# Output store path made uniform over all eight blocks of a tile, and the weight-rounding helper given an explicit slot argument

A Trainium2 kernel in raw Bass, reviewed for correctness before it was run.

## The reference

~~~python
import numpy as np
import jax
import jax.numpy as jnp
def _softmax(x, axis=-1):
    return jax.nn.softmax(x, axis=axis)
def _gelu(x):
    return jax.nn.gelu(x, approximate=True)
def _silu(x):
    return jax.nn.silu(x)
def _sigmoid(x):
    return jax.nn.sigmoid(x)
def _layernorm(x, axis=-1, eps=1e-05):
    m = jnp.mean(x, axis=axis, keepdims=True)
    v = jnp.var(x, axis=axis, keepdims=True)
    return (x - m) / jnp.sqrt(v + eps)
def _scatter_add(tgt, idx, src, axis=0):
    return tgt.at[idx].add(src)
def _segment_sum(src, seg, n):
    return jax.ops.segment_sum(src, seg, n)
kernel_name = 'mk_adaln_ffn_d1_seqx_r4_2dda2a'
def setup_inputs(seed: int=0):
    np.random.seed(seed)
    _w = jnp.asarray
    def _rec_inputs():
        import jax
        import jax.numpy as jnp
        _rk = jax.random.key(seed)
        x = -0.000125 + 0.9999 * jax.random.normal(jax.random.fold_in(_rk, 1), (32, 64, 1024), jnp.float32)
        _lenS = 64 - jax.random.randint(jax.random.fold_in(_rk, 7), (32,), 0, max(1, 64 // 4) + 1, jnp.int32)
        _lenS2 = 64 - jax.random.randint(jax.random.fold_in(_rk, 8), (32,), 0, max(1, 64 // 4) + 1, jnp.int32)
        itok_B_0_7 = jax.random.randint(jax.random.fold_in(_rk, 11), (32,), 0, 8, jnp.int32)
        return (x, itok_B_0_7)
    x, itok_B_0_7 = _rec_inputs()
    def _L0_cond_setup():
        import jax, jax.numpy as jnp
        import numpy as np
        TOP_K = 2
        LANG_BIAS = 5.0
        SCALING = 32.0 / 16.0
        LANGUAGE_PAD_ID = -1
        key = jax.random.key(seed)
        ks = jax.random.split(key, 6)
        B, T, D, O, E, R = (4, 512, 1024, 1024, 8, 16)
        x = jax.random.normal(ks[0], (B, T, D), dtype=jnp.float32)
        language_ids = jax.random.randint(ks[1], (B,), 0, E).astype(jnp.int64)
        W = jax.random.normal(ks[2], (O, D), dtype=jnp.float32) * (1.0 / np.sqrt(D))
        Wr = jax.random.normal(ks[3], (E, D), dtype=jnp.float32) * (1.0 / np.sqrt(D))
        A = jax.random.normal(ks[4], (E, R, D), dtype=jnp.float32) * (1.0 / np.sqrt(D))
        Bm = jax.random.normal(ks[5], (O, R), dtype=jnp.float32) * 0.0
        Bm = jnp.broadcast_to(Bm, (E, O, R)) + jax.random.normal(ks[5], (E, O, R), dtype=jnp.float32) * 0.02
        return {'x': x, 'language_ids': language_ids, 'W': W, 'Wr': Wr, 'A': A, 'B': Bm}
    _L0_cond_all = _L0_cond_setup()
    _L0_cond_in = {k: v for k, v in _L0_cond_all.items() if k in ('W', 'Wr', 'A', 'B')}
    del _L0_cond_all
    def _L0_ffn_setup():
        import jax, jax.numpy as jnp
        import numpy as np
        B_, S, D_IN, D_OUT = (4, 512, 1024, 1024)
        N, RANK, ALPHA = (8, 16, 32)
        SCALE = ALPHA / RANK
        key = jax.random.key(seed)
        kx, ka, kb, kw, kbias = jax.random.split(key, 5)
        x = jax.random.normal(kx, (B_, S, D_IN), dtype=jnp.float32)
        lora_A = jax.random.normal(ka, (N, RANK, D_IN), dtype=jnp.float32) * (1.0 / np.sqrt(D_IN))
        lora_B = jax.random.normal(kb, (N, D_OUT, RANK), dtype=jnp.float32) * (1.0 / np.sqrt(RANK))
        W = jax.random.normal(kw, (D_OUT, D_IN), dtype=jnp.float32) * (1.0 / np.sqrt(D_IN))
        bias = jax.random.normal(kbias, (D_OUT,), dtype=jnp.float32) * 0.01
        lora_weights = jnp.full((N,), 1.0 / N, dtype=jnp.float32)
        return {'x': x, 'lora_A': lora_A, 'lora_B': lora_B, 'W': W, 'bias': bias, 'lora_weights': lora_weights}
    _L0_ffn_all = _L0_ffn_setup()
    _L0_ffn_in = {k: v for k, v in _L0_ffn_all.items() if k in ('lora_A', 'lora_B', 'W', 'bias', 'lora_weights')}
    del _L0_ffn_all
    return {'x': x, 'itok_B_0_7': itok_B_0_7, 'L0_cond_W': _L0_cond_in['W'], 'L0_cond_Wr': _L0_cond_in['Wr'], 'L0_cond_A': _L0_cond_in['A'], 'L0_cond_B': _L0_cond_in['B'], 'L0_ffn_lora_A': _L0_ffn_in['lora_A'], 'L0_ffn_lora_B': _L0_ffn_in['lora_B'], 'L0_ffn_W': _L0_ffn_in['W'], 'L0_ffn_bias': _L0_ffn_in['bias'], 'L0_ffn_lora_weights': _L0_ffn_in['lora_weights']}
def reference(x, itok_B_0_7, L0_cond_W, L0_cond_Wr, L0_cond_A, L0_cond_B, L0_ffn_lora_A, L0_ffn_lora_B, L0_ffn_W, L0_ffn_bias, L0_ffn_lora_weights):
    import jax
    import jax.numpy as jnp
    def _L0_cond_ref(x, language_ids, W, Wr, A, B):
        import jax, jax.numpy as jnp
        import numpy as np
        TOP_K = 2
        LANG_BIAS = 5.0
        SCALING = 32.0 / 16.0
        LANGUAGE_PAD_ID = -1
        base = jnp.einsum('btd,od->bto', x, W)
        E = Wr.shape[0]
        logits = jnp.einsum('btd,ed->bte', x.astype(jnp.float32), Wr.astype(jnp.float32))
        expert_targets = language_ids
        valid = expert_targets >= 0
        tgt = jnp.where(valid, expert_targets, 0)
        bias = jax.nn.one_hot(tgt, E, dtype=logits.dtype) * LANG_BIAS
        bias = jnp.where(valid[:, None], bias, 0.0)
        logits = logits + bias[:, None, :]
        topw, topi = jax.lax.top_k(logits, TOP_K)
        weights = jax.nn.softmax(topw, axis=-1)
        gates = jnp.sum(jax.nn.one_hot(topi, E, dtype=weights.dtype) * weights[..., None], axis=-2)
        gates = gates.astype(x.dtype)
        h = jnp.einsum('btd,erd->bter', x, A)
        lora_out = jnp.einsum('bter,bte,eor->bto', h, gates, B)
        return base + SCALING * lora_out
    def _L0_ffn_ref(x, lora_A, lora_B, W, bias, lora_weights):
        import jax, jax.numpy as jnp
        import numpy as np
        B_, S, D_IN, D_OUT = (4, 512, 1024, 1024)
        N, RANK, ALPHA = (8, 16, 32)
        SCALE = ALPHA / RANK
        h = jnp.einsum('bsd,nrd->nbsr', x, lora_A)
        coef = (SCALE * lora_weights)[:, None, None]
        lora_out = jnp.einsum('nbsr,nor->bso', h, lora_B * coef)
        base = jnp.einsum('bsd,od->bso', x, W) + bias
        return base + lora_out
    x = x + _L0_ffn_ref(_L0_cond_ref(x, itok_B_0_7, L0_cond_W, L0_cond_Wr, L0_cond_A, L0_cond_B), L0_ffn_lora_A, L0_ffn_lora_B, L0_ffn_W, L0_ffn_bias, L0_ffn_lora_weights)
    return x
_drawn_inputs = setup_inputs
def setup_inputs(seed=0):
    import zlib
    import numpy as np
    out = dict(_drawn_inputs(seed))
    spreads = {'L0_ffn_lora_weights': (0.125, 0.2)}
    factors = {'L0_cond_Wr': 4.778, 'L0_ffn_bias': 8.0}
    for name, (base, spread) in spreads.items():
        noise = np.random.default_rng([zlib.crc32(name.encode()), seed]).standard_normal(out[name].shape)
        drawn = base * np.exp(spread * noise) if base else spread * noise
        out[name] = jnp.asarray(drawn.astype(out[name].dtype))
    for name, factor in factors.items():
        out[name] = (out[name] * factor).astype(out[name].dtype)
    return out
~~~

## The kernel before

This version passed the check below.

~~~python
import concourse.bass as bass
from concourse import mybir
from contextlib import ExitStack
ROWS, D = 2048, 1024
P = 128
KD = D // P
E, R = 8, 16
ER = E * R
HALF = 512
NH = D // HALF
TILE = 512
TILES = ROWS // TILE
SUBS = TILE // P
SEQ = 64
KM = KD + 1
GROUP = 3
GROUPS = KM // GROUP
HR = ER + E
LANG_BIAS = 5.0
SCALING = 2.0
BELOW = -3.0e38
RAW = 4
STAGES = 4
M_BANKS = 6
C_BANK = [6, 7, 4, 5]
T_BANK = 6
FT_BANK = [4, 5, 6, 7, 1, 2, 3, 4, 5, 6, 7, 1, 4, 5, 6, 7]
M_BANK0 = [0, 2, 1]
WARM_UP = 8
PIECES = [("F00", 0), ("W0", 1), ("F01", 2), ("F02", 3), ("F03", 0), ("W1", 1), ("W2", 2),
          ("F10", 3), ("F11", 0), ("F12", 1), ("F13", 2), ("A", 3)]
X_SLOT = [3, 0, 1, 2]
def adaln_ffn(nc, x, ids, w_blocks, wr, a, lora_a, lora_b, ffn_w, bias, lora_weights, out):
    f32, f32r, i32 = mybir.dt.float32, mybir.dt.float32r, mybir.dt.int32
    ALU = mybir.AluOpType
    ACT = mybir.ActivationFunctionType
    AX = mybir.AxisListType
    slot_of, loaded = {}, {}
    fills = [0] * RAW
    for name, slot in PIECES:
        fills[slot] += 1
        slot_of[name], loaded[name] = slot, 16 * fills[slot]
    FILLS_X = [fills[s] + (GROUPS - 1) * (s < GROUP) for s in X_SLOT]
    M_BLOCKS = KM * NH
    STORED = [16 * (KD // STAGES + (s == STAGES - 1)) for s in range(STAGES)]
    ctx = ExitStack()
    with ctx:
        def sb(name, shape, dt=f32):
            return ctx.enter_context(nc.sbuf_tensor(name, shape, dt))
        def sem(name):
            return ctx.enter_context(nc.semaphore(name))
        raw = sb("raw", [P, RAW, 1024])
        m_hi = sb("m_hi", [P, KM, D], f32r)
        m_lo = sb("m_lo", [P, KM, D], f32r)
        fx_hi = sb("fx_hi", [P, 2, KD, 512], f32r)
        fx_lo = sb("fx_lo", [P, 2, KD, 512], f32r)
        w_hi = sb("w_hi", [P, GROUP, KD, P], f32r)
        w_lo = sb("w_lo", [P, GROUP, KD, P], f32r)
        aw = sb("aw", [P, KD, 2 * HR], f32r)
        wr_raw = sb("wr_raw", [P, KD, E])
        g_hi = sb("g_hi", [P, TILE], f32r)
        g_lo = sb("g_lo", [P, TILE], f32r)
        stage = sb("stage", [P, STAGES, TILE])
        h_part = sb("h_part", [P, SUBS, HR])
        hl = sb("hl", [P, SUBS, HR])
        gh = sb("gh", [P, SUBS, ER])
        ident = sb("ident", [P, P])
        coef = sb("coef", [P, 1])
        bias_col = sb("bias_col", [P, KD])
        ids_raw = sb("ids_raw", [P, ROWS // P], i32)
        ids_rank = sb("ids_rank", [P, ROWS // P])
        rank = sb("rank", [P, ROWS // P, E])
        lang = sb("lang", [P, ROWS // P, E])
        logits = sb("logits", [P, SUBS, E])
        rest = sb("rest", [P, SUBS, E])
        hit = sb("hit", [P, 2, SUBS, E])
        score = sb("score", [P, 2, SUBS, E])
        best = sb("best", [P, 2, SUBS])
        top = sb("top", [P, 2, SUBS])
        first = sb("first", [P, SUBS, E])
        second = sb("second", [P, SUBS, E])
        gap = sb("gap", [P, SUBS])
        expo = sb("expo", [P, SUBS])
        denom = sb("denom", [P, SUBS])
        inv = sb("inv", [P, SUBS])
        weight = sb("weight", [P, 2, SUBS])
        part = sb("part", [P, 2, SUBS, E])
        gates = sb("gates", [P, SUBS, E])
        ps = ctx.enter_context(nc.psum_tensor("ps", [P, 8, 512], f32))
        af_hi, af_lo = m_hi[:, KM - 1, :], m_lo[:, KM - 1, :]
        bf_hi, bf_lo = m_hi[:, KM - 2, :], m_lo[:, KM - 2, :]
        AF_STAGE, BF_STAGE = [0, 2], [1, 3]
        halves = [slice(h * HALF, (h + 1) * HALF) for h in range(NH)]
        raw_loaded = [sem(f"raw_loaded{s}") for s in range(RAW)]
        af_loaded = [sem(f"af_loaded{h}") for h in range(NH)]
        bf_loaded = [sem(f"bf_loaded{h}") for h in range(NH)]
        coef_loaded = sem("coef_loaded")
        wr_loaded = sem("wr_loaded")
        ids_loaded = sem("ids_loaded")
        bias_loaded = sem("bias_loaded")
        af_hi_done, af_lo_done = sem("af_hi_done"), sem("af_lo_done")
        bf_hi_done, bf_lo_done = sem("bf_hi_done"), sem("bf_lo_done")
        ft_hi_done = sem("ft_hi_done")
        ft0_even_lo = sem("ft0_even_lo")
        ft0_odd_lo = sem("ft0_odd_lo")
        ft1_lo = sem("ft1_lo")
        w_hi_done, w_lo_done = sem("w_hi_done"), sem("w_lo_done")
        w_front_lo = sem("w_front_lo")
        aw_hi_done, aw_lo_done = sem("aw_hi_done"), sem("aw_lo_done")
        x_hi_done, x_lo_done = sem("x_hi_done"), sem("x_lo_done")
        ft_product = sem("ft_product")
        ft_added = sem("ft_added")
        m_product = sem("m_product")
        m_hi_done = sem("m_hi_done")
        bank_read = sem("bank_read")
        ident_zero = sem("ident_zero")
        ident_ready = sem("ident_ready")
        rank_ready = sem("rank_ready")
        ids_ready = sem("ids_ready")
        lang_hit = sem("lang_hit")
        lang_ready = sem("lang_ready")
        h_product = sem("h_product")
        h_part_read = sem("h_part_read")
        hl_ready = sem("hl_ready")
        logits_ready = sem("logits_ready")
        top_ready = [sem(f"top_ready{i}") for i in range(2)]
        hit_ready = [sem(f"hit_ready{i}") for i in range(2)]
        score_ready = [sem(f"score_ready{i}") for i in range(2)]
        best_ready = [sem(f"best_ready{i}") for i in range(2)]
        chosen = [sem(f"chosen{i}") for i in range(2)]
        rest_ready = sem("rest_ready")
        gap_ready = sem("gap_ready")
        expo_ready = sem("expo_ready")
        denom_ready = sem("denom_ready")
        inv_ready = sem("inv_ready")
        weight_ready = [sem(f"weight_ready{i}") for i in range(2)]
        part_ready = sem("part_ready")
        gates_ready = sem("gates_ready")
        gh_ready = sem("gh_ready")
        g_turned = sem("g_turned")
        g_hi_done = sem("g_hi_done")
        g_lo_done = sem("g_lo_done")
        out_product = sem("out_product")
        x_staged = sem("x_staged")
        half_staged = sem("half_staged")
        stage_free = [sem(f"stage_free{s}") for s in range(STAGES)]
        block = ctx.enter_context(nc.Block())
        @block.sync
        def _(sp):
            dram = {"A": a} | {f"W{d}": w_blocks[d] for d in range(GROUP)}
            dram |= {f"F{h}{q}": ffn_w[h, q] for h in range(NH) for q in range(KD // 2)}
            def load_low_rank(h):
                sp.dma_start(stage[:, AF_STAGE[h], :], lora_a[:, halves[h]]).then_inc(af_loaded[h], 16)
                sp.dma_start(stage[:, BF_STAGE[h], :], lora_b[:, halves[h]]).then_inc(bf_loaded[h], 16)
                if h == 0:
                    sp.dma_start(coef[:, :], lora_weights.rearrange("(e a) -> e a", a=1)
                                 .unsqueeze(1).to_broadcast([E, R, 1])).then_inc(coef_loaded, 16)
            ended = {"F03": [(ft0_even_lo, 1), (ft0_odd_lo, 1)], "W1": [(w_lo_done, 1), (w_front_lo, 1)],
                     "W2": [(ft0_even_lo, 2), (ft0_odd_lo, 2)], "F10": [(ft0_even_lo, 3), (ft0_odd_lo, 3)],
                     "F11": [(ft0_even_lo, 4), (ft0_odd_lo, 4)], "F12": [(w_lo_done, 2), (w_front_lo, 2)], "F13": [(w_lo_done, 3)],
                     "A": [(ft1_lo, 2)]}
            load_low_rank(0)
            for name, slot in PIECES:
                for s, count in ended.get(name, []):
                    sp.wait_ge(s, count)
                sp.dma_start(raw[:, slot, :], dram[name]).then_inc(raw_loaded[slot], 16)
                if name == "F00":
                    load_low_rank(1)
            sp.dma_start(wr_raw[:, :, :], wr).then_inc(wr_loaded, 16)
            for b in range(P // SEQ):
                sp.dma_start(ids_raw[SEQ * b:SEQ * (b + 1), :], ids[b, :].partition_broadcast(SEQ))\
                  .then_inc(ids_loaded, 16)
            sp.dma_start(bias_col[:, :], bias).then_inc(bias_loaded, 16)
            for d in range(GROUP, KM):
                if d < 2 * GROUP:
                    sp.wait_ge(ft1_lo, 2 * (d - GROUP) + 4)
                else:
                    sp.wait_ge(w_lo_done, d - GROUP + 1)
                sp.dma_start(raw[:, d % GROUP, :], w_blocks[d]).then_inc(raw_loaded[d % GROUP], 16)
            def load_x(t, used):
                for i in range(4):
                    sp.wait_ge(*used(i))
                    sp.dma_start(raw[:, X_SLOT[i], :], x[bass.ds(4 * t + i, 1), :, :]
                                 .rearrange("a p n -> (a p) n")).then_inc(raw_loaded[X_SLOT[i]], 16)
            def store(t):
                for ob in range(KD):
                    dst = out[bass.ds(KD * t + ob, 1), :, :].rearrange("a p n -> (a p) n")
                    cols = slice(0, TILE)
                    if ob == KD - 1:
                        sp.wait_ge(half_staged, t + 1)
                        sp.dma_start(dst[:, 0:TILE // 2], stage[:, ob % STAGES, 0:TILE // 2])\
                          .then_inc(stage_free[ob % STAGES], 16)
                        cols = slice(TILE // 2, TILE)
                    sp.wait_ge(bank_read, M_BLOCKS + KD * t + ob + 1)
                    sp.dma_start(dst[:, cols], stage[:, ob % STAGES, cols]).then_inc(stage_free[ob % STAGES], 16)
            load_x(0, lambda i: (aw_lo_done, 2) if i == 0 else (w_lo_done, KM - GROUP + i))
            with sp.Fori(0, TILES - 1) as t:
                load_x(t + 1, lambda i: (x_lo_done, 4 * t + i + 1))
                store(t)
            store(TILES - 1)
            for s in range(STAGES):
                sp.wait_ge(stage_free[s], 16 + STORED[s] * TILES)
        @block.scalar
        def _(act):
            def hi_af(h):
                act.wait_ge(af_loaded[h], 16)
                nc.scalar.activation(af_hi[:, halves[h]], stage[:, AF_STAGE[h], :], ACT.Copy).then_inc(af_hi_done, 1)
            def hi_bf(h):
                act.wait_ge(coef_loaded, 16)
                act.wait_ge(bf_loaded[h], 16)
                nc.scalar.activation(bf_hi[:, halves[h]], stage[:, BF_STAGE[h], :], ACT.Copy, scale=coef[:, 0:1])\
                  .then_inc(bf_hi_done, 1)
            def hi_ft(h, *chunks):
                for c in chunks:
                    half = halves[c % 2]
                    act.wait_ge(ft_added, KD * h + c + 1)
                    nc.scalar.activation(fx_hi[:, h, c, :], raw[:, slot_of[f"F{h}{c // 2}"], half],
                                         ACT.Copy).then_inc(ft_hi_done, 1)
            def hi_w(j, count):
                act.wait_ge(raw_loaded[slot_of[f"W{j}"] if isinstance(count, str) else j],
                            loaded[count] if isinstance(count, str) else count)
                nc.scalar.activation(w_hi[:, j, :, :].rearrange("p c n -> p (c n)"),
                                     raw[:, slot_of[f"W{j}"] if isinstance(count, str) else j, :],
                                     ACT.Copy).then_inc(w_hi_done, 1)
            def hi_m(n, d, h, b):
                act.wait_ge(m_product, n + 1)
                nc.scalar.activation(m_hi[:, bass.ds(d, 1), h * HALF:(h + 1) * HALF].rearrange("p a n -> p (a n)"),
                                     ps[:, b, :], ACT.Copy).then_inc(m_hi_done, 1)
            def hi_x(t, i, parity):
                act.wait_ge(raw_loaded[X_SLOT[i]], 16 * FILLS_X[i] + 16 * (t + 1))
                dst = fx_hi[:, bass.ds(parity, 1), 2 * i:2 * i + 2, :].rearrange("p a c n -> p (a c n)")
                nc.scalar.activation(dst, raw[:, X_SLOT[i], :], ACT.Copy).then_inc(x_hi_done, 1)
            hi_af(0)
            hi_bf(0)
            hi_af(1)
            hi_ft(0, 0, 1)
            hi_bf(1)
            hi_w(0, "W0")
            hi_ft(0, 2, 3, 4, 5, 6, 7)
            hi_w(1, "W1")
            hi_w(2, "W2")
            hi_m(0, 0, 0, M_BANK0[0])
            hi_ft(1, 0, 1, 2, 3)
            hi_m(1, 1, 0, M_BANK0[1])
            hi_ft(1, 4, 5, 6, 7)
            hi_m(2, 2, 0, M_BANK0[2])
            act.wait_ge(raw_loaded[slot_of["A"]], loaded["A"])
            nc.scalar.activation(aw[:, :, 0:ER], raw[:, slot_of["A"], :].rearrange("p (c n) -> p c n", c=KD),
                                 ACT.Copy).then_inc(aw_hi_done, 1)
            act.wait_ge(wr_loaded, 16)
            nc.scalar.activation(aw[:, :, ER:HR], wr_raw[:, :, :], ACT.Copy).then_inc(aw_hi_done, 1)
            with act.Fori(1, GROUPS) as g:
                for j in range(GROUP):
                    hi_m(2 * GROUP * g - GROUP + j, GROUP * (g - 1) + j, 1, GROUP + j)
                    hi_w(j, 16 * fills[j] + 16 * g)
                for j in range(GROUP):
                    hi_m(2 * GROUP * g + j, GROUP * g + j, 0, j)
            for j in range(GROUP):
                for i in ((0, 1), (2,), (3,))[j]:
                    hi_x(0, i, 0)
                hi_m(M_BLOCKS - GROUP + j, KM - GROUP + j, 1, GROUP + j)
            def window(t):
                for s in range(SUBS):
                    act.wait_ge(h_product, SUBS * t + s + 1)
                    nc.scalar.activation(h_part[:, s, :], ps[:, C_BANK[s], HR:2 * HR], ACT.Copy)\
                      .then_inc(h_part_read, 1)
                act.wait_ge(gap_ready, t + 1)
                nc.scalar.activation(expo[:, :], gap[:, :], ACT.Exp).then_inc(expo_ready, 1)
                act.wait_ge(g_turned, t + 1)
                nc.scalar.activation(g_hi[:, :], ps[:, T_BANK, :], ACT.Copy).then_inc(g_hi_done, 1)
            with act.Fori(0, TILES - 1) as t:
                window(t)
                for i in range(4):
                    hi_x(t + 1, i, (t + 1) % 2)
            window(TILES - 1)
        @block.gpsimd
        def _(pool):
            def lo(dst, src, hi, hi_ready, count, done):
                pool.wait_ge(hi_ready, count)
                nc.gpsimd.tensor_tensor(dst, src, hi.bitcast(f32), ALU.subtract).then_inc(done, 1)
            def lo_ft(h, c, done):
                lo(fx_lo[:, h, c, :], raw[:, slot_of[f"F{h}{c // 2}"], halves[c % 2]], fx_hi[:, h, c, :],
                   ft_hi_done, KD * h + c + 1, done)
            def lo_w(j, slot, count, start=0):
                lo(w_lo[:, j, start:, :].rearrange("p c n -> p (c n)"), raw[:, slot, start * P:],
                   w_hi[:, j, start:, :].rearrange("p c n -> p (c n)"), w_hi_done, count, w_lo_done)
            for s in range(STAGES):
                pool.sem_inc(stage_free[s], 16)
            nc.gpsimd.memset(ident[:, :], 0.0).then_inc(ident_zero, 1)
            pool.wait_ge(ident_zero, 1)
            nc.gpsimd.affine_select(out=ident[:, :], in_=ident[:, :], compare_op=ALU.not_equal, fill=1.0,
                                    base=0, pattern=[[-1, P]], channel_multiplier=1).then_inc(ident_ready, 1)
            lo_ft(0, 0, ft0_even_lo)
            lo_w(0, slot_of["W0"], 1, start=KD // 2)
            for c in (2, 4, 6):
                lo_ft(0, c, ft0_even_lo)
            lo_w(1, slot_of["W1"], 2, start=KD // 2)
            lo_w(2, slot_of["W2"], 3)
            for c in range(KD):
                lo_ft(1, c, ft1_lo)
            lo(aw[:, :, HR:HR + ER], raw[:, slot_of["A"], :].rearrange("p (c n) -> p c n", c=KD), aw[:, :, 0:ER],
               aw_hi_done, 1, aw_lo_done)
            lo(aw[:, :, HR + ER:2 * HR], wr_raw[:, :, :], aw[:, :, ER:HR], aw_hi_done, 2, aw_lo_done)
            with pool.Fori(1, GROUPS) as g:
                for j in range(GROUP):
                    lo_w(j, j, GROUP * g + j + 1)
            with pool.Fori(0, TILES // 2) as pair:
                for par in range(2):
                    t = 2 * pair + par
                    for i in range(4):
                        lo(fx_lo[:, par, 2 * i:2 * i + 2, :].rearrange("p c n -> p (c n)"), raw[:, X_SLOT[i], :],
                           fx_hi[:, par, 2 * i:2 * i + 2, :].rearrange("p c n -> p (c n)"),
                           x_hi_done, 4 * t + i + 1, x_lo_done)
                    pool.wait_ge(x_lo_done, 4 * t + 4)
                    for ob in range(KD):
                        pool.wait_ge(stage_free[ob % STAGES], STORED[ob % STAGES] * t + 16 * (ob // STAGES + 1))
                        nc.gpsimd.tensor_tensor(stage[:, ob % STAGES, :], fx_hi[:, par, ob, :].bitcast(f32),
                                                fx_lo[:, par, ob, :].bitcast(f32), ALU.add).then_inc(x_staged, 1)
        @block.vector
        def _(dve):
            mult, add, eq = ALU.mult, ALU.add, ALU.is_equal
            def lo_af(h):
                dve.wait_ge(af_hi_done, h + 1)
                nc.vector.tensor_tensor(af_lo[:, halves[h]], stage[:, AF_STAGE[h], :],
                                        af_hi[:, halves[h]].bitcast(f32), ALU.subtract).then_inc(af_lo_done, 1)
            def lo_bf(h):
                dve.wait_ge(bf_hi_done, h + 1)
                nc.vector.scalar_tensor_tensor(out=bf_lo[:, halves[h]], in0=stage[:, BF_STAGE[h], :],
                                               scalar=coef[:, 0:1], in1=bf_hi[:, halves[h]].bitcast(f32),
                                               op0=mult, op1=ALU.subtract).then_inc(bf_lo_done, 1)
            def add_ft(h, *chunks):
                for c in chunks:
                    piece = f"F{h}{c // 2}"
                    half = raw[:, slot_of[piece], halves[c % 2]]
                    dve.wait_ge(raw_loaded[slot_of[piece]], loaded[piece])
                    dve.wait_ge(ft_product, KD * h + c + 1)
                    nc.vector.scalar_tensor_tensor(out=half, in0=ps[:, FT_BANK[KD * h + c], :], scalar=SCALING,
                                                   in1=half, op0=mult, op1=add).then_inc(ft_added, 1)
            def lo_ft0(c):
                dve.wait_ge(ft_hi_done, c + 1)
                nc.vector.tensor_tensor(fx_lo[:, 0, c, :], raw[:, slot_of[f"F0{c // 2}"], halves[c % 2]],
                                        fx_hi[:, 0, c, :].bitcast(f32), ALU.subtract).then_inc(ft0_odd_lo, 1)
            def lo_w_front(j):
                dve.wait_ge(w_hi_done, j + 1)
                nc.vector.tensor_tensor(w_lo[:, j, 0:KD // 2, :].rearrange("p c n -> p (c n)"),
                                        raw[:, slot_of[f"W{j}"], 0:KD // 2 * P],
                                        w_hi[:, j, 0:KD // 2, :].rearrange("p c n -> p (c n)").bitcast(f32),
                                        ALU.subtract).then_inc(w_front_lo, 1)
            def lo_m(n, d, h, b):
                cols = m_hi[:, bass.ds(d, 1), h * HALF:(h + 1) * HALF].rearrange("p a n -> p (a n)")
                dst = m_lo[:, bass.ds(d, 1), h * HALF:(h + 1) * HALF].rearrange("p a n -> p (a n)")
                dve.wait_ge(m_hi_done, n + 1)
                nc.vector.tensor_tensor(dst, ps[:, b, :], cols.bitcast(f32), ALU.subtract).then_inc(bank_read, 1)
            lo_af(0)
            lo_bf(0)
            add_ft(0, 0, 1)
            lo_af(1)
            lo_ft0(1)
            lo_bf(1)
            add_ft(0, 2, 3)
            lo_w_front(0)
            add_ft(0, 4)
            lo_ft0(3)
            add_ft(0, 5, 6)
            lo_ft0(5)
            add_ft(0, 7)
            lo_ft0(7)
            lo_w_front(1)
            lo_m(0, 0, 0, M_BANK0[0])
            add_ft(1, 0, 1, 2, 3)
            lo_m(1, 1, 0, M_BANK0[1])
            add_ft(1, 4, 5, 6, 7)
            lo_m(2, 2, 0, M_BANK0[2])
            for e in range(E):
                ins = nc.vector.memset(rank[:, :, e:e + 1], float(E - e))
            ins.then_inc(rank_ready, 1)
            dve.wait_ge(ids_loaded, 16 * P // SEQ)
            nc.vector.tensor_scalar(ids_rank[:, :], ids_raw[:, :], -1.0, float(E), mult, add).then_inc(ids_ready, 1)
            dve.wait_ge(rank_ready, 1)
            dve.wait_ge(ids_ready, 1)
            nc.vector.tensor_tensor(lang[:, :, :], rank[:, :, :],
                                    ids_rank[:, :].unsqueeze(2).to_broadcast([P, ROWS // P, E]), eq)\
              .then_inc(lang_hit, 1)
            dve.wait_ge(lang_hit, 1)
            nc.vector.tensor_scalar(lang[:, :, :], lang[:, :, :], LANG_BIAS, None, mult).then_inc(lang_ready, 1)
            with dve.Fori(1, GROUPS) as g:
                for j in range(GROUP):
                    lo_m(2 * GROUP * g - GROUP + j, GROUP * (g - 1) + j, 1, GROUP + j)
                for j in range(GROUP):
                    lo_m(2 * GROUP * g + j, GROUP * g + j, 0, j)
            for j in range(GROUP):
                lo_m(M_BLOCKS - GROUP + j, KM - GROUP + j, 1, GROUP + j)
            dve.wait_ge(lang_ready, 1)
            dve.wait_ge(bias_loaded, 16)
            def spread(v):
                return v.unsqueeze(2).to_broadcast([P, SUBS, E])
            def choose(t, i, src):
                nc.vector.tensor_reduce(top[:, i, :], src[:, :, :], AX.X, ALU.max).then_inc(top_ready[i], 1)
                dve.wait_ge(top_ready[i], t + 1)
                nc.vector.tensor_tensor(hit[:, i, :, :], src[:, :, :], spread(top[:, i, :]), eq)\
                  .then_inc(hit_ready[i], 1)
                dve.wait_ge(hit_ready[i], t + 1)
                nc.vector.tensor_tensor(score[:, i, :, :], hit[:, i, :, :], rank[:, 0:SUBS, :], mult)\
                  .then_inc(score_ready[i], 1)
                dve.wait_ge(score_ready[i], t + 1)
                nc.vector.tensor_reduce(best[:, i, :], score[:, i, :, :], AX.X, ALU.max).then_inc(best_ready[i], 1)
                dve.wait_ge(best_ready[i], t + 1)
                nc.vector.tensor_tensor((first, second)[i][:, :, :], score[:, i, :, :], spread(best[:, i, :]), eq)\
                  .then_inc(chosen[i], 1)
                dve.wait_ge(chosen[i], t + 1)
            def window(t):
                for s in range(SUBS):
                    dve.wait_ge(h_part_read, SUBS * t + s + 1)
                    nc.vector.tensor_tensor(hl[:, s, :], ps[:, C_BANK[s], 0:HR], h_part[:, s, :], add)\
                      .then_inc(hl_ready, 1)
                dve.wait_ge(hl_ready, SUBS * t + SUBS)
                nc.vector.tensor_tensor(logits[:, :, :], hl[:, :, ER:HR], lang[:, bass.ds(SUBS * t, SUBS), :], add)\
                  .then_inc(logits_ready, 1)
                dve.wait_ge(logits_ready, t + 1)
                choose(t, 0, logits)
                nc.vector.scalar_tensor_tensor(out=rest[:, :, :], in0=first[:, :, :], scalar=BELOW,
                                               in1=logits[:, :, :], op0=mult, op1=add).then_inc(rest_ready, 1)
                dve.wait_ge(rest_ready, t + 1)
                choose(t, 1, rest)
                nc.vector.tensor_tensor(gap[:, :], top[:, 1, :], top[:, 0, :], ALU.subtract).then_inc(gap_ready, 1)
                dve.wait_ge(expo_ready, t + 1)
                nc.vector.tensor_scalar(denom[:, :], expo[:, :], 1.0, None, add).then_inc(denom_ready, 1)
                dve.wait_ge(denom_ready, t + 1)
                nc.vector.reciprocal(inv[:, :], denom[:, :]).then_inc(inv_ready, 1)
                dve.wait_ge(inv_ready, t + 1)
                nc.vector.tensor_scalar(weight[:, 0, :], inv[:, :], SCALING, None, mult).then_inc(weight_ready[0], 1)
                dve.wait_ge(weight_ready[0], t + 1)
                nc.vector.tensor_tensor(weight[:, 1, :], expo[:, :], weight[:, 0, :], mult)\
                  .then_inc(weight_ready[1], 1)
                dve.wait_ge(weight_ready[1], t + 1)
                for i in range(2):
                    ins = nc.vector.tensor_tensor(part[:, i, :, :], (first, second)[i][:, :, :],
                                                  spread(weight[:, i, :]), mult)
                ins.then_inc(part_ready, 1)
                dve.wait_ge(part_ready, t + 1)
                nc.vector.tensor_tensor(gates[:, :, :], part[:, 0, :, :], part[:, 1, :, :], add)\
                  .then_inc(gates_ready, 1)
                dve.wait_ge(gates_ready, t + 1)
                for s in range(SUBS):
                    ins = nc.vector.tensor_tensor(
                        gh[:, s, :].rearrange("p (e r) -> p e r", r=R),
                        hl[:, s, 0:ER].rearrange("p (e r) -> p e r", r=R),
                        gates[:, s, :].unsqueeze(2).to_broadcast([P, E, R]), mult)
                ins.then_inc(gh_ready, 1)
                dve.wait_ge(g_hi_done, t + 1)
                nc.vector.tensor_tensor(g_lo[:, :], ps[:, T_BANK, :], g_hi[:, :].bitcast(f32), ALU.subtract)\
                  .then_inc(g_lo_done, 1)
                for ob in range(KD):
                    dve.wait_ge(out_product, KD * t + ob + 1)
                    dve.wait_ge(x_staged, KD * t + ob + 1)
                    for part_of in ((slice(0, TILE),), (slice(0, TILE // 2), slice(TILE // 2, TILE)))[ob == KD - 1]:
                        st = stage[:, ob % STAGES, part_of]
                        nc.vector.scalar_tensor_tensor(
                            out=st, in0=ps[:, ob % 4, part_of], scalar=bias_col[:, ob:ob + 1], in1=st, op0=add,
                            op1=add).then_inc(bank_read if part_of.stop == TILE else half_staged, 1)
            with dve.Fori(0, TILES) as t:
                window(t)
        @block.tensor
        def _(pe):
            def ft(h, *chunks):
                for c in chunks:
                    n = KD * h + c
                    before = [m for m in range(n) if FT_BANK[m] == FT_BANK[n]]
                    if before:
                        pe.wait_ge(ft_added, before[-1] + 1)
                    cols, dst = slice(c * P, (c + 1) * P), ps[:, FT_BANK[n], :]
                    pe.wait_ge(bf_hi_done, h + 1)
                    pe.wait_ge(af_hi_done, c // 4 + 1)
                    nc.tensor.matmul(dst, af_hi[:, cols], bf_hi[:, halves[h]], start=True, stop=False)
                    pe.wait_ge(af_lo_done, c // 4 + 1)
                    nc.tensor.matmul(dst, af_lo[:, cols], bf_hi[:, halves[h]], start=False, stop=False)
                    pe.wait_ge(bf_lo_done, h + 1)
                    nc.tensor.matmul(dst, af_hi[:, cols], bf_lo[:, halves[h]], start=False, stop=True)\
                      .then_inc(ft_product, 1)
            def m_block(j, h, b, arriving=False, two_makers=False):
                for c in range(KD):
                    if arriving and h == 0:
                        if c in (2, 4):
                            ft(1, c // 2 + 1)
                        pe.wait_ge(ft_hi_done, c + 1)
                    if h == 0 and two_makers and c % (KD // 2) == 0:
                        pe.wait_ge(w_lo_done if c else w_front_lo, j + 1)
                    if arriving and h == 1:
                        pe.wait_ge(ft1_lo, c + 1)
                    nc.tensor.matmul(ps[:, b, :], w_lo[:, j, c, :], fx_hi[:, h, c, :], start=(c == 0), stop=False)
                    if arriving and h == 0:
                        pe.wait_ge(ft0_odd_lo if c % 2 else ft0_even_lo, c // 2 + 1)
                    nc.tensor.matmul(ps[:, b, :], w_hi[:, j, c, :], fx_lo[:, h, c, :], start=False, stop=False)
                for c in range(KD):
                    ins = nc.tensor.matmul(ps[:, b, :], w_hi[:, j, c, :], fx_hi[:, h, c, :],
                                           start=False, stop=(c == KD - 1))
                ins.then_inc(m_product, 1)
            pe.wait_ge(ident_ready, 1)
            for _ in range(WARM_UP):
                nc.tensor.matmul(ps[:, 7, 0:P], ident[:, :], ident[:, :], start=True, stop=True)
            ft(0, *range(KD))
            ft(1, 0, 1)
            m_block(0, 0, M_BANK0[0], arriving=True, two_makers=True)
            pe.wait_ge(ft_added, KD)
            m_block(1, 0, M_BANK0[1], two_makers=True)
            ft(1, *range(4, KD))
            pe.wait_ge(ft_added, KD + 4)
            pe.wait_ge(w_lo_done, 3)
            m_block(2, 0, M_BANK0[2])
            pe.wait_ge(ft_added, NH * KD)
            for j in range(GROUP):
                m_block(j, 1, GROUP + j, arriving=(j == 0))
            with pe.Fori(1, GROUPS) as g:
                for h in range(NH):
                    for j in range(GROUP):
                        if h == 0:
                            pe.wait_ge(w_lo_done, GROUP * g + j + 1)
                        pe.wait_ge(bank_read, 2 * GROUP * g + GROUP * h + j - 2)
                        m_block(j, h, GROUP * h + j)
            def h_and_logits(t, par, n):
                s, c, low = n // (2 * KD), n // 2 % KD, n % 2
                rows, dst = slice(s * P, (s + 1) * P), ps[:, C_BANK[s], 0:2 * HR]
                if s == 2 and n % (2 * KD) == 0:
                    pe.wait_ge(bank_read, M_BLOCKS)
                if not low:
                    nc.tensor.matmul(dst, fx_hi[:, par, c, rows], aw[:, c, :], start=(c == 0), stop=False)
                    return
                ins = nc.tensor.matmul(dst[:, HR:2 * HR], fx_lo[:, par, c, rows], aw[:, c, 0:HR],
                                       start=False, stop=(c == KD - 1))
                if c == KD - 1:
                    ins.then_inc(h_product, 1)
            def features(t, ob, par):
                cols, dst = slice(ob * P, (ob + 1) * P), ps[:, ob % 4, :]
                pe.wait_ge(bank_read, M_BLOCKS - 3 + KD * t + ob)
                products = [(low, high, c) for c in range(KD) for low, high in ((m_lo, fx_hi), (m_hi, fx_lo))]
                products += [(m_hi, fx_hi, c) for c in range(KD)]
                for i, (m, fx, c) in enumerate(products):
                    nc.tensor.matmul(dst, m[:, c, cols], fx[:, par, c, :], start=(i == 0), stop=False)
                    if ob == 0:
                        for n in range(SUBS * 2 * KD * i // len(products), SUBS * 2 * KD * (i + 1) // len(products)):
                            h_and_logits(t, par, n)
            def turn(t):
                pe.wait_ge(gh_ready, t + 1)
                for s in range(SUBS):
                    ins = nc.tensor.transpose(ps[:, T_BANK, s * P:(s + 1) * P], gh[:, s, :], ident[:, :])
                ins.then_inc(g_turned, 1)
            def ranks(ob):
                cols, dst = slice(ob * P, (ob + 1) * P), ps[:, ob % 4, :]
                nc.tensor.matmul(dst, m_lo[:, KD, cols], g_hi[:, :], start=False, stop=False)
                nc.tensor.matmul(dst, m_hi[:, KD, cols], g_lo[:, :], start=False, stop=False)
                nc.tensor.matmul(dst, m_hi[:, KD, cols], g_hi[:, :], start=False, stop=True)\
                  .then_inc(out_product, 1)
            pe.wait_ge(aw_lo_done, 2)
            with pe.Fori(0, TILES // 2) as pair:
                for par in range(2):
                    t = 2 * pair + par
                    pe.wait_ge(x_lo_done, 4 * t + 4)
                    for ob in range(KD):
                        features(t, ob, par)
                        if ob == 2:
                            turn(t)
                        if ob == 3:
                            pe.wait_ge(g_lo_done, t + 1)
                            for n in range(3):
                                ranks(n)
                        if ob >= 3:
                            ranks(ob)
def kernel(x, itok_B_0_7, L0_cond_W, L0_cond_Wr, L0_cond_A, L0_cond_B, L0_ffn_lora_A, L0_ffn_lora_B, L0_ffn_W,
           L0_ffn_bias, L0_ffn_lora_weights):
    import numpy as np
    import concourse.bacc as bacc
    from concourse.bass_utils import run_bass_kernel_spmd
    n = np.asarray
    xt = n(x).reshape(TILES, TILE, KD // 2, 2, P).transpose(0, 2, 4, 3, 1).reshape(-1, P, 1024)
    w = n(L0_cond_W).reshape(KD, P, KD, P).transpose(2, 1, 0, 3).reshape(KD, P, 1024)
    b = n(L0_cond_B).transpose(1, 0, 2).reshape(KD, P, ER).transpose(1, 0, 2).reshape(1, P, 1024)
    arrays = {
        "x": xt,
        "ids": n(itok_B_0_7).reshape(-1, P // SEQ).T,
        "w_blocks": np.concatenate([w, b]),
        "wr": n(L0_cond_Wr).reshape(E, KD, P).transpose(2, 1, 0),
        "a": n(L0_cond_A).reshape(ER, KD, P).transpose(2, 1, 0).reshape(P, 1024),
        "lora_a": n(L0_ffn_lora_A).reshape(ER, D),
        "lora_b": n(L0_ffn_lora_B).transpose(0, 2, 1).reshape(ER, D),
        "ffn_w": n(L0_ffn_W).reshape(NH, HALF, KD // 2, 2, P).transpose(0, 2, 4, 3, 1).reshape(NH, KD // 2, P, 1024),
        "bias": n(L0_ffn_bias).reshape(KD, P).T,
        "lora_weights": n(L0_ffn_lora_weights),
    }
    nc = bacc.Bacc("TRN2", target_bir_lowering=False, num_devices=1)
    args, given = [], {}
    for name, v in arrays.items():
        v = np.ascontiguousarray(v)
        given[f"in_{name}"] = v
        args.append(nc.dram_tensor(f"in_{name}", v.shape, mybir.dt.from_np(v.dtype), kind="ExternalInput").ap())
    args.append(nc.dram_tensor("out_t", (TILES * KD, P, TILE), mybir.dt.float32, kind="ExternalOutput").ap())
    adaln_ffn(nc, *args)
    got = run_bass_kernel_spmd(nc, [given], core_ids=[0]).results[0]["out_t"]
    return got.reshape(TILES, KD, P, TILE).transpose(0, 3, 1, 2).reshape(n(x).shape)
~~~

## The change

The last output block of each tile used to be finished and stored in two halves, with a semaphore and a per-slot count table kept only for that case. This version finishes and stores every block in one piece, so all four stage slots share the same arithmetic: two stores of 16 per tile. `hi_w` now takes its raw slot and its wait count as plain arguments instead of deciding from the type of `count`. The arithmetic of the kernel is meant to stay the same.

~~~diff
--- before.py
+++ after.py
@@ -41,9 +41,8 @@
         fills[slot] += 1
         slot_of[name], loaded[name] = slot, 16 * fills[slot]
     FILLS_X = [fills[s] + (GROUPS - 1) * (s < GROUP) for s in X_SLOT]
     M_BLOCKS = KM * NH
-    STORED = [16 * (KD // STAGES + (s == STAGES - 1)) for s in range(STAGES)]
     ctx = ExitStack()
     with ctx:
         def sb(name, shape, dt=f32):
             return ctx.enter_context(nc.sbuf_tensor(name, shape, dt))
@@ -141,9 +140,8 @@
         g_hi_done = sem("g_hi_done")
         g_lo_done = sem("g_lo_done")
         out_product = sem("out_product")
         x_staged = sem("x_staged")
-        half_staged = sem("half_staged")
         stage_free = [sem(f"stage_free{s}") for s in range(STAGES)]
         block = ctx.enter_context(nc.Block())
         @block.sync
         def _(sp):
@@ -183,24 +181,18 @@
                     sp.dma_start(raw[:, X_SLOT[i], :], x[bass.ds(4 * t + i, 1), :, :]
                                  .rearrange("a p n -> (a p) n")).then_inc(raw_loaded[X_SLOT[i]], 16)
             def store(t):
                 for ob in range(KD):
-                    dst = out[bass.ds(KD * t + ob, 1), :, :].rearrange("a p n -> (a p) n")
-                    cols = slice(0, TILE)
-                    if ob == KD - 1:
-                        sp.wait_ge(half_staged, t + 1)
-                        sp.dma_start(dst[:, 0:TILE // 2], stage[:, ob % STAGES, 0:TILE // 2])\
-                          .then_inc(stage_free[ob % STAGES], 16)
-                        cols = slice(TILE // 2, TILE)
                     sp.wait_ge(bank_read, M_BLOCKS + KD * t + ob + 1)
-                    sp.dma_start(dst[:, cols], stage[:, ob % STAGES, cols]).then_inc(stage_free[ob % STAGES], 16)
+                    sp.dma_start(out[bass.ds(KD * t + ob, 1), :, :].rearrange("a p n -> (a p) n"),
+                                 stage[:, ob % STAGES, :]).then_inc(stage_free[ob % STAGES], 16)
             load_x(0, lambda i: (aw_lo_done, 2) if i == 0 else (w_lo_done, KM - GROUP + i))
             with sp.Fori(0, TILES - 1) as t:
                 load_x(t + 1, lambda i: (x_lo_done, 4 * t + i + 1))
                 store(t)
             store(TILES - 1)
             for s in range(STAGES):
-                sp.wait_ge(stage_free[s], 16 + STORED[s] * TILES)
+                sp.wait_ge(stage_free[s], 16 + 16 * TILES * KD // STAGES)
         @block.scalar
         def _(act):
             def hi_af(h):
                 act.wait_ge(af_loaded[h], 16)
@@ -215,13 +207,11 @@
                     half = halves[c % 2]
                     act.wait_ge(ft_added, KD * h + c + 1)
                     nc.scalar.activation(fx_hi[:, h, c, :], raw[:, slot_of[f"F{h}{c // 2}"], half],
                                          ACT.Copy).then_inc(ft_hi_done, 1)
-            def hi_w(j, count):
-                act.wait_ge(raw_loaded[slot_of[f"W{j}"] if isinstance(count, str) else j],
-                            loaded[count] if isinstance(count, str) else count)
-                nc.scalar.activation(w_hi[:, j, :, :].rearrange("p c n -> p (c n)"),
-                                     raw[:, slot_of[f"W{j}"] if isinstance(count, str) else j, :],
+            def hi_w(j, slot, count):
+                act.wait_ge(raw_loaded[slot], count)
+                nc.scalar.activation(w_hi[:, j, :, :].rearrange("p c n -> p (c n)"), raw[:, slot, :],
                                      ACT.Copy).then_inc(w_hi_done, 1)
             def hi_m(n, d, h, b):
                 act.wait_ge(m_product, n + 1)
                 nc.scalar.activation(m_hi[:, bass.ds(d, 1), h * HALF:(h + 1) * HALF].rearrange("p a n -> p (a n)"),
@@ -234,12 +224,12 @@
             hi_bf(0)
             hi_af(1)
             hi_ft(0, 0, 1)
             hi_bf(1)
-            hi_w(0, "W0")
+            hi_w(0, slot_of["W0"], loaded["W0"])
             hi_ft(0, 2, 3, 4, 5, 6, 7)
-            hi_w(1, "W1")
-            hi_w(2, "W2")
+            hi_w(1, slot_of["W1"], loaded["W1"])
+            hi_w(2, slot_of["W2"], loaded["W2"])
             hi_m(0, 0, 0, M_BANK0[0])
             hi_ft(1, 0, 1, 2, 3)
             hi_m(1, 1, 0, M_BANK0[1])
             hi_ft(1, 4, 5, 6, 7)
@@ -251,9 +241,9 @@
             nc.scalar.activation(aw[:, :, ER:HR], wr_raw[:, :, :], ACT.Copy).then_inc(aw_hi_done, 1)
             with act.Fori(1, GROUPS) as g:
                 for j in range(GROUP):
                     hi_m(2 * GROUP * g - GROUP + j, GROUP * (g - 1) + j, 1, GROUP + j)
-                    hi_w(j, 16 * fills[j] + 16 * g)
+                    hi_w(j, j, 16 * fills[j] + 16 * g)
                 for j in range(GROUP):
                     hi_m(2 * GROUP * g + j, GROUP * g + j, 0, j)
             for j in range(GROUP):
                 for i in ((0, 1), (2,), (3,))[j]:
@@ -312,9 +302,9 @@
                            fx_hi[:, par, 2 * i:2 * i + 2, :].rearrange("p c n -> p (c n)"),
                            x_hi_done, 4 * t + i + 1, x_lo_done)
                     pool.wait_ge(x_lo_done, 4 * t + 4)
                     for ob in range(KD):
-                        pool.wait_ge(stage_free[ob % STAGES], STORED[ob % STAGES] * t + 16 * (ob // STAGES + 1))
+                        pool.wait_ge(stage_free[ob % STAGES], 16 * (KD // STAGES) * t + 16 * (ob // STAGES + 1))
                         nc.gpsimd.tensor_tensor(stage[:, ob % STAGES, :], fx_hi[:, par, ob, :].bitcast(f32),
                                                 fx_lo[:, par, ob, :].bitcast(f32), ALU.add).then_inc(x_staged, 1)
         @block.vector
         def _(dve):
@@ -452,13 +442,11 @@
                   .then_inc(g_lo_done, 1)
                 for ob in range(KD):
                     dve.wait_ge(out_product, KD * t + ob + 1)
                     dve.wait_ge(x_staged, KD * t + ob + 1)
-                    for part_of in ((slice(0, TILE),), (slice(0, TILE // 2), slice(TILE // 2, TILE)))[ob == KD - 1]:
-                        st = stage[:, ob % STAGES, part_of]
-                        nc.vector.scalar_tensor_tensor(
-                            out=st, in0=ps[:, ob % 4, part_of], scalar=bias_col[:, ob:ob + 1], in1=st, op0=add,
-                            op1=add).then_inc(bank_read if part_of.stop == TILE else half_staged, 1)
+                    st = stage[:, ob % STAGES, :]
+                    nc.vector.scalar_tensor_tensor(out=st, in0=ps[:, ob % 4, :], scalar=bias_col[:, ob:ob + 1],
+                                                   in1=st, op0=add, op1=add).then_inc(bank_read, 1)
             with dve.Fori(0, TILES) as t:
                 window(t)
         @block.tensor
         def _(pe):
~~~

## The check

The check is the build for the chip, then a run in the instruction-level simulator with its race detector on. The run must end, and the outputs must be finite and agree with the reference within bounds. The ways it can end:

A. it passes
B. a data race: two accesses to the same memory (SBUF, PSUM or DRAM) that nothing orders, a PSUM bank conflict among them
C. a semaphore race: a wait that different increments can meet, or an increment or clear that is not ordered with a wait and can change what the wait sees
D. deadlock or hang: instructions wait on each other for ever, whether the build finds the cycle, the simulator stops, or the run times out
E. NaN or inf turns up in an output or on the way
F. wrong values: finite, but they differ from the reference by more than the check allows
G. a read of memory that was never written or still holds another tile's data, or an access out of bounds
H. the build refuses the kernel: no space, an operand or instruction that the hardware rules do not allow, or a check of the builder such as low-precision accumulation
I. the chip stops the program with an error

## The review, before the run

**Stage slots and `stage_free` (most changed, highest risk).** GpSimd writes a slot with x, VectorE adds the product and bias in place, and SP stores it.
- Each slot now gets 16 from `pool.sem_inc(stage_free[s], 16)`, then 16 per store, with two stores per tile (ob = s and ob = s + 4).
- GpSimd waits for `16 * (KD // STAGES) * t + 16 * (ob // STAGES + 1)`, which is 32t + 16 for ob 0..3 and 32t + 32 for ob 4..7.
- At t = 0 the first wait needs 16, the initial credit alone. The second needs 32, so the store of ob - 4 must have landed.
- At t = 1 the first wait needs 48, so both stores of tile 0 must have landed. Slot 3 needs no third store, because ob 7 is stored once.
- The final SP wait is 16 + 16·4·8//4 = 144. The total is 16 + 8·16 = 144, so it is met exactly and covers every store.

**Two DMAs in flight on one semaphore.** The Trainium skill's DMA page warns that a partial count from one transfer can satisfy a wait meant for another. The store of ob + 4 needs `bank_read`, which needs `x_staged` for ob + 4, which needs `stage_free` past the store of ob. Each slot therefore has at most one store in flight. The old slot 3 could have two half-stores outstanding, so this version is stricter.

**`bank_read` count.** The 18 `lo_m` calls give M_BLOCKS = 18, then there is one increment per output block. Previously only the second half of block 7 incremented it, so the total is unchanged.
- SP waits for 18 + 8t + ob + 1, exactly the increment of the VectorE write it stores.
- PE waits for `M_BLOCKS - 3 + KD * t + ob`, the read of the block four earlier in the same bank.
- For tile t + 1, ob 3, the wait is 18 + 8(t + 1), which covers the now whole read of bank 3 at ob 7.
- At t = 0, ob 0, the wait of 15 covers blocks 12..14 in banks 0..2. Banks 4 and 5 are guarded by the s == 2 wait for 18. No PSUM overlap is introduced.

**Deadlock.** In trip t, SP runs `load_x(t + 1, ...)`, which waits for `x_lo_done` up to 4t + 4. GpSimd produces those before staging tile t, so SP reaches `store(t)` without needing any of the stores of `store(t)` itself. Staging ob 4 waits for the store of ob 0, which needs `out_product`. PE's features for ob 4 need `bank_read` of ob 0, and `ranks(0)` is issued at ob 3. The chain has no cycle, and dropping `half_staged` removes one edge.

**Leftover names.** `STORED`, `half_staged`, `part_of` and the inner `cols` of `store` have no remaining use.

**`hi_w`.** W0, W1 and W2 resolve to slots 1, 1, 2 with counts 16, 32, 32, as before. In the loop, `hi_w(j, j, 16 * fills[j] + 16 * g)` gives slot j and 48 + 16g, also as before. All four call sites pass three arguments, and GpSimd's `lo_w` still reads the same slots.

**Shapes and legality.** The destination `out[bass.ds(...)].rearrange("a p n -> (a p) n")` is [128, 512], matching `stage[:, ob % STAGES, :]`. It is the form `load_x` already uses, and the old code stored full-width blocks for ob 0..6. The VectorE instruction has one PSUM tensor input and one SBUF tensor input over 512 fp32, one bank, the same as the earlier seven blocks.

**Early use of `stage`.** Low-rank staging of `lora_a` and `lora_b` ends long before GpSimd stages x. That order goes through `af_lo_done`, `bf_lo_done` and the M blocks, and is untouched.

**Numerics and uninitialised data.** The same per-element operations run in the same order. The full width of slot 3 is written by GpSimd before VectorE reads it. Each `out` block is written once, completely.

**Least trust.** The place is the `stage_free` arithmetic on slot 3, where three separate expressions had to change together. They agree: 32 per tile in the increments, in the GpSimd wait and in the final total.

Chances: A 96%, B 1%, C 1%, D 1%, E 0%, F 0.5%, G 0%, H 0.5%, I 0%.

Forecast: A

## The result

The version passed the check.

## Which parts matter

Each of these was run through the same check:

- the change without its part at lines 145 to 195 (from `half_staged = sem("half_staged")`) of the kernel before: deadlocked ("DeadlockException: Deadlock detected! / simulate(): machine quiescent with 42 timeline(s) still parked — deadlock: /   core 0 I-2109: parked on DeviceAcquire { device: Engine { engine: PE, component: WAIT_STAGE }, role: OTHER, parts: DeviceParts { mask: 65535, mode: 0 } }")

## Why

**Store and its wait.** In the code, SP's `store` comes first (in the `sync` block). It waits for `sp.wait_ge(bank_read, M_BLOCKS + KD * t + ob + 1)` before it issues the store. The increment comes later, in the `vector` block, on the in-place `scalar_tensor_tensor` that ends in `.then_inc(bank_read, 1)`. `bank_read` reaches 18 from the `lo_m` calls and then rises by one per output block, so block ob of tile t is number 18 + 8t + ob + 1. The wait is met only when the slot holds the finished block.

**The one run with a part left out.** It covers lines 145 to 195 of the kernel before: the `half_staged` semaphore and the body of `store`. Without that part SP still executes `sp.wait_ge(half_staged, t + 1)` at `ob == KD - 1`, while the new VectorE loop increments only `bank_read`. The waiter is in the `sync` block. The holder should be the later `vector` block, where no increment of `half_staged` remains. SP parks at block 7 of tile 0, since it needs 1 and the count stays 0.

The rest can be counted from the code; the message does not spell it out:
- `load_x(1, ...)` came before `store(0)`, so tile 1 still starts.
- GpSimd needs 32 + 16 = 48 on slot 3 at block 3 of tile 1. The slot holds the credit of 16 plus block 3's store of 16, which is 32.
- VectorE therefore stops after tile 1's block 2, with `bank_read` at 18 + 11 = 29.
- TensorE needs 15 + 8 + 7 = 30 for tile 1's block 7.

The message shows one instruction, I-2109, parked on acquiring TensorE's `WAIT_STAGE`, out of 42 parked timelines. That fits this chain, but the message does not name the semaphore. The run decides one point: with VectorE's increment gone, the store's half-block wait could not stay. The opposite half-change was not run.

**`stage_free`.** `pool.sem_inc(stage_free[s], 16)` gives 16, and two stores per tile give 32, on every slot. GpSimd waits for `16 * (KD // STAGES) * t + 16 * (ob // STAGES + 1)`, which is 32t + 16 or 32t + 32. Each value requires every earlier store from the slot to have landed, so the refill cannot overwrite data still being read. SP's last wait, `16 + 16 * TILES * KD // STAGES`, is 144, and the increments total 16 + 8·16 = 144.

Slips here, none of them run:
- GpSimd keeping the old slot 3 figure of 48 per tile would ask for 64 at tile 1's block 3, where only 48 arrives. It would wait for ever.
- The old final wait would ask for 16 + 48·4 = 208 on slot 3, against 144.
- A first term of 0 in GpSimd's wait would let it write tile 1 over blocks still being stored.

**PSUM banks.** TensorE waits for `M_BLOCKS - 3 + KD * t + ob`, which from the fifth output block on is the read of the block four earlier in the same bank; the first four wait for 15 to 18, the reads by `lo_m`. Block 7's increment now sits on a whole-bank read instead of a second half, so the meaning of the count is unchanged. Had VectorE kept two halves and put `bank_read` on each, the count would run ahead by one per tile, and later waits would pass early (not run).

**`hi_w`.** The calls resolve to slots 1, 1, 2 with counts 16, 32, 32, and in the loop to slot j with 48 + 16g. These are the old values.

**Not settled.** The `hi_w` rewrite, the GpSimd wait, the final SP wait and the VectorE loop were not left out one at a time. For those the evidence is the pass of the whole and the arithmetic above.

## On a chip

No chip run is shown, so speed is open, including whether the tail of each tile grows without the half-block store. For the reuse of stage slots, the Trainium skill's page on DMA bandwidth and descriptors says only the full 16 means all data has landed; each slot has at most one store in flight and GpSimd waits for its full count, so the code keeps to that rule.

## The review in hindsight

The forecast was right. The deciding step was the `stage_free` sum done for all three places at once: 32 per tile in the increments, the same 32 in GpSimd's wait, and 144 against 144 at the end. The `bank_read` step mattered as much, noting that "Previously only the second half of block 7 incremented it, so the total is unchanged".

One point was right but short. The review dealt with `half_staged` in two short remarks, "dropping `half_staged` removes one edge" and "have no remaining use", and gave the least trust only to the `stage_free` expressions. The run with the store part left out deadlocked, by the counts above on this pair: a wait on SP against an increment deleted on VectorE. The review's conclusion about it was still correct, because both ends are gone in the version judged.

## What to carry to other kernels

When a change removes a semaphore, find every wait and every increment of it across all engines and check that both ends go together; the run above, with the wait left and the increment gone, deadlocked. The engine named in such a deadlock message may stand several waits away from the missing increment, so follow the counts back to it. When the number of stores per buffer slot changes, recompute the refill wait from the new count per tile and the final drain wait from the new total.
